# Quantised gated feed-forward, selective state-space mixer, second gated feed-forward

A Trainium2 kernel in raw Bass, and a series of changes to it. Each change is traced through the code, then its result is given.

The kernel works on two sequences in steps of 512 tokens, cut into half-steps in which part A is the first feed-forward, part B the state-space mixer and part C the second feed-forward. A setup phase loads the weights, those of the feed-forwards as integers, turns most of them on PE through a ring of four PSUM banks `q`, and lets Act and DVE copy them out, the feed-forward ones as bf16 and the `in` and `x` ones as fp16 high and low parts. In each half-step PE runs the products in the order of `tensor_order`, Act applies Silu, Exp and Ln and makes the high parts, DVE does the normalisation, convolution and recurrence, and Pool makes low parts and roots. All ordering between engines is by explicit counting semaphores: `q_full` and the entries of `READER` guard the banks, `t_full`, `t_hi` and `t_lo` guard the transposes in `tp`, and others count chunks, turns and half-steps.

## The inputs

The reference program's inputs, by name, type and shape:

~~~text
L0_attn_x: float32 [2, 2048, 256]
L0_attn_in_proj_w: float32 [1024, 256]
L0_attn_conv_w: float32 [512, 1, 4]
L0_attn_conv_b: float32 [512]
L0_attn_x_proj_w: float32 [272, 512]
L0_attn_dt_proj_w: float32 [128, 16]
L0_attn_dt_proj_b: float32 [128]
L0_attn_A_log: float32 [128]
L0_attn_D: float32 [512]
L0_attn_C_proj_w: float32 [512, 128]
L0_attn_out_proj_w: float32 [256, 512]
L0_ffn_w_gate: int32 [768, 256]
L0_ffn_w_up: int32 [768, 256]
L0_ffn_w_down: int32 [256, 768]
~~~

## The kernel

This version passes the check below. Parts that the changes do not touch are left out, as marked.

~~~python
from contextlib import ExitStack
import concourse.bass as bass
from concourse import mybir
P = 128
B, L, D = 2, 2048, 256
TILE = 512
NB = TILE // P
STEPS = L // TILE
KD = D // P
HID = 768
HC = HID // P
INNER = 512
IC = INNER // P
N = 128
RANK = 16
TAPS = 4
EPS = 1e-5
QUANT = 1.0 / 127.0
XS = 256.0
SMALL = 0.0625
F32, F16, BF16, I32 = mybir.dt.float32, mybir.dt.float16, mybir.dt.bfloat16, mybir.dt.int32
U32 = mybir.dt.uint32
ALU = mybir.AluOpType
ACT = mybir.ActivationFunctionType
AX = mybir.AxisListType
RING = 4
SSM_STEPS = 8
LAST = 2 * STEPS
LOOPS = STEPS - 1
def has(part, h):
    return {"A": -1 <= h <= LAST - 2, "B": 0 <= h <= LAST - 1, "C": 1 <= h <= LAST}[part]
def tensor_order(h):
    if h == -1:
        return [("fill", "early", -1), ("turn", "A", -1), ("fill", "up", -1), ("gu0", "A", -1),
                ("gu1", "A", -1), ("turn", "A", 0), ("gu2", "A", -1), ("fill", "down", -1),
                ("fill", "in", -1), ("fill", "delta", -1), ("down", "A", -1), ("fill", "late", -1),
                ("gu0", "A", 0), ("turn", "Bnext", -1)]
    if h == 0:
        steps = [("ix", "B"), ("iz", "B"), ("gu1", "A"), ("gu2", "A"), ("xp", "B"), ("down", "A"), ("cp", "B")]
    else:
        steps = [("ix", "B"), ("turn", "C"), ("iz", "B"), ("gu0", "C"), ("gu1", "C"), ("gu2", "C"),
                 ("xp", "B"), ("turn", "A"), ("down", "C"), ("gu0", "A"), ("gu1", "A"), ("gu2", "A"),
                 ("cp", "B"), ("down", "A")]
    steps += [("out0", "B"), ("out1", "B"), ("turn", "Bnext"), ("out2", "B")]
    return [(what, part, h) for what, part in steps if has("A" if part == "Bnext" else part, h)]
PARTS = [(w, j) for w in "gud" for j in range(HC // 2)]
FILLS = {"early": [(w, j) for j in range(HC // 2 - 1) for w in "gu"],
         "up": [(w, HC // 2 - 1) for w in "gu"],
         "down": [("d", j) for j in range(HC // 2)],
         "in": [("i", j) for j in range(4)],
         "delta": [("dt", 0)],
         "late": [("x", 0), ("c", 0), ("o", 0), ("o", 1), ("t", 0)]}
def plan():
    number, reader, count = {}, {}, dict.fromkeys(("turn", "ffn", "token", "ring", "w_dve", "w_act"), 0)
    def take(family, part, h, n=1):
        number[family, part, h] = count[family]
        count[family] += n
# ... lines 58 to 84 left out
NUMBER, READER = plan()
PER_LOOP = {family: NUMBER[family, part, 3] - NUMBER[family, part, 1]
# ... lines 87 to 90 left out
class Half:
    def __init__(self, h, i=0):
        self.h, self.i = h, i
        self.b, self.f = h % 2, 1 - h % 2
    def has(self, part):
        return has(part, self.h)
    def at(self, first, family):
        return first + PER_LOOP[family] * self.i
    def number(self, family, part, more=0, back=0):
        return self.at(NUMBER[family, part, self.h - back] + more, family)
    def index(self, more=0):
        return self.at(self.h + more, "half")
# ... lines 103 to 106 left out
    def bank(self, key, n):
        at = NUMBER["ring", key, self.h] + n
        return at % RING, at // RING + 1 + PER_LOOP["ring"] // RING * self.i
# ... lines 110 to 118 left out
def macaron(nc, x, in_w, conv_w, conv_b, xp_w, dt_w, dt_b, a_log, d_skip, c_w, out_w, wg, wu, wd, out):
    with ExitStack() as ctx:
        def sb(name, shape, dt=F32):
            return ctx.enter_context(nc.sbuf_tensor(name, shape, dt))
        def psum(name):
            return ctx.enter_context(nc.psum_tensor(name, [P, 512], F32))
        def sem(name):
            return ctx.enter_context(nc.semaphore(name))
        S2 = range(B)
        X = [sb(f"x{s}", [P, NB, D]) for s in S2]
        XPRE = [sb(f"xpre{s}", [P, NB, D]) for s in S2]
        XH = [sb(f"xh{s}", [P, KD, TILE], F16) for s in S2]
        XL = [sb(f"xl{s}", [P, KD, TILE], F16) for s in S2]
        HH = [sb(f"hh{s}", [P, HC, TILE], F16) for s in S2]
        HL = [sb(f"hl{s}", [P, HC, TILE], F16) for s in S2]
        XI = [sb(f"xi{s}", [P, IC, TILE + 4]) for s in S2]
        XC = [sb(f"xc{s}", [P, IC, TILE]) for s in S2]
        SZ = [sb(f"sz{s}", [P, IC, TILE]) for s in S2]
        YU = [sb(f"yu{s}", [P, IC, TILE]) for s in S2]
        HS = [sb(f"hs{s}", [P, TILE]) for s in S2]
        CARRY = sb("carry", [P, B])
        XN = sb("xn", [P, NB, D])
        XCH = sb("xch", [P, IC, TILE], F16)
        XCL = sb("xcl", [P, IC, TILE], F16)
        SG = sb("sg", [P, 2, TILE])
        H = sb("h", [P, 3, TILE])
        SP = sb("sp", [P, TILE])
        DL = sb("dl", [P, TILE])
        DA = sb("da", [P, TILE])
        EX = sb("ex", [P, TILE])
        BM = sb("bm", [P, TILE])
        SER = sb("ser", [P, TILE])
        AB = sb("ab", [P, TILE])
        BB = sb("bb", [P, TILE])
        ST, MV, MN, VO, VI, VE, RS = ({k: sb(f"{name}_{k}", [P, NB, *w]) for k in ("A", "Bnext", "C")}
                                      for name, w in (("st", [6]), ("mv", [3]), ("mn", []), ("vo", []),
                                                      ("vi", []), ("ve", []), ("rs", [])))
        NEGH = sb("negh", [P, NB])
        IDN = sb("idn", [P, P])
        WG2, WG3, WU2, WU3 = (sb(n, [P, KD, HID], BF16) for n in ("wg2", "wg3", "wu2", "wu3"))
        WD2, WD3 = (sb(n, [P, HC, D], BF16) for n in ("wd2", "wd3"))
        WG = sb("wg", [P, KD, HID], BF16)
        WU = sb("wu", [P, KD, HID], BF16)
        WD = sb("wd", [P, HC, D], BF16)
        WIH = sb("wih", [P, KD, 2 * INNER], F16)
        WIL = sb("wil", [P, KD, 2 * INNER], F16)
        WXH = [sb(f"wxh{n}", [P, IC, N], F16) for n in range(2)]
        WXL = [sb(f"wxl{n}", [P, IC, N], F16) for n in range(2)]
        WC = sb("wc", [P, INNER])
        WO = sb("wo", [P, IC, D])
        CW = sb("cw", [P, IC, TAPS])
        CB = sb("cb", [P, IC])
        DS = sb("ds", [P, IC])
        DTB = sb("dtb", [P, 1])
        AL = sb("al", [P, 1])
        A = sb("a", [P, 1])
        NM = sb("nm", [P, 1], I32)
        IA = sb("ia", [P, 1])
        ONE = sb("one", [P, 1])
        SPARE = sb("spare", [1, 5])
        NSM = sb("nsm", [P, 1])
        NA = sb("na", [P, 1])
        WMX = sb("wmx", [P, 2 * HC + KD])
        GUD = slice(0, 2 * HC), slice(2 * HC, 2 * HC + KD)
        OVER = sb("over", [P, 2 * HC + KD])
        FLAG = sb("flag", [1, 2], I32)
        ER = sb("er", [P, 1])
        EK = sb("ek", [P, 1])
        EY = sb("ey", [P, 1])
        E2 = sb("e2", [P, 1], I32)
        HSC = sb("hsc", [P, HC])
        HSM = sb("hsm", [P, HC])
        HSI = sb("hsi", [P, HC])
        RMX = sb("rmx", [P, 2 * IC])
        RSC = sb("rsc", [P, 2 * IC])
        RIV = sb("riv", [P, 2 * IC])
        XSC = sb("xsc", [P, 1])
        CBA = sb("cba", [P, IC])
        XCB = sb("xcb", [P, IC])
        XM = sb("xm", [P, 1])
        XMB = sb("xmb", [P, P])
        XRM = sb("xrm", [P, 2])
        XRS = sb("xrs", [P, 2])
        XRI = sb("xri", [P, 2])
        DTN = sb("dtn", [P, RANK])
        XPD = sb("xpd", [RANK, INNER])
        DTT = sb("dtt", [RANK, N])
        NGI = HH[0][:, :, :].bitcast(I32).rearrange("p c (u f) -> p (c u) f", f=D)
        NUI = HL[0][:, :, :].bitcast(I32).rearrange("p c (u f) -> p (c u) f", f=D)
        NDI = HH[1][:, :, :].bitcast(I32).rearrange("p c t -> p (c t)").rearrange("p (a h) -> p a h", h=HID)
        NG = SZ[0][:, 0:3, :].rearrange("p c (u f) -> p (c u) f", f=D)
        NU = SZ[1][:, 0:3, :].rearrange("p c (u f) -> p (c u) f", f=D)
        ND = YU[0][:, 0:3, :].rearrange("p c t -> p (c t)").rearrange("p (a h) -> p a h", h=HID)
        NI = XC[0][:, :, :].rearrange("p c (u f) -> p (c u) f", f=D)
        NIS = XC[1][:, :, :].rearrange("p c (u f) -> p (c u) f", f=D)
        NX = YU[1][:, 0, :]
        NXS = YU[0][:, 3, :]
        NTS = SZ[0][:, 3, :]
        NC = YU[1][:, 1, :].rearrange("p (m n) -> p m n", n=N)
        NO = YU[1][:, 2:4, :]
# ... lines 219 to 262 left out
        def _(sp):
# ... lines 264 to 269 left out
            sp.dma_start(NI, in_w.rearrange("(c p) f -> p c f", p=P)).then_inc(ld["i"], 16)
            sp.dma_start(NX, xp_w[RANK:RANK + N, :]).then_inc(ld["x"], 16)
            sp.dma_start(XPD[:, :], xp_w[0:RANK, :]).then_inc(ld["dt"], 16)
            sp.dma_start(DTN[:, :], dt_w).then_inc(ld["dt"], 16)
            sp.dma_start(CW[:, :, :], conv_w.rearrange("(m p) o k -> p m (o k)", p=P)).then_inc(ld["small"], 16)
            sp.dma_start(CB[:, :], conv_b.rearrange("(m p) -> p m", p=P), allow_slow_non_contiguous=True).then_inc(ld["small"], 16)
# ... lines 276 to 280 left out
            def half(g):
                if g.has("A") and g.h > 0:
                    sp.wait_ge(res_done, 2 * g.number("token", "A", back=2) + 2)
                    sp.dma_start(XPRE[g.f][:, :, :], xrows(g.f, g.tile("A"))).then_inc(ld_x[g.f], 16)
                if g.has("C"):
                    for j in range(2):
                        blocks = slice(2 * j, 2 * j + 2)
                        sp.wait_ge(res_done, 2 * g.number("token", "C") + j + 1)
                        sp.dma_start(orows(g.f, g.tile("C"))[:, blocks, :], X[g.f][:, blocks, :])\
                            .then_inc(st_y[g.f], 16)
# ... lines 291 to 298 left out
        def _(pool):
# ... lines 300 to 304 left out
            def root(g, k):
                pool.wait_ge(ln_step, 4 * g.number("turn", k) + 4)
                pool.tensor_tensor(RS[k][:, :], VE[k][:, :], NEGH[:, 0:NB], ALU.pow).then_inc(rs_ready, 1)
            pool.wait_ge(negh_ready, 1)
# ... lines 309 to 329 left out
            def half(g):
                if g.h == 0:
                    conv_low(g, (0, 1, 2))
                    hidden_low(g, "A", (0, 1))
                    conv_low(g, (3,))
                    hidden_low(g, "A", range(2, HC))
                if g.has("C"):
                    root(g, "C")
                    if g.has("B"):
                        conv_low(g, (0, 1))
                    hidden_low(g, "C", (0,))
                    if g.has("B"):
                        conv_low(g, (2,))
                    hidden_low(g, "C", (1, 2))
                    if g.has("B"):
                        conv_low(g, (3,))
                    hidden_low(g, "C", (3,))
                if g.has("A") and g.h > 0:
                    root(g, "A")
                if g.has("C"):
                    hidden_low(g, "C", range(HC - 2, HC))
                if g.has("A") and g.h != 0:
                    hidden_low(g, "A")
                if g.has("B"):
                    gate_y(g)
                if g.has("A"):
                    root(g, "Bnext")
# ... lines 357 to 362 left out
            half(Half(LAST))
        @block.scalar
        def _(act):
            for j in range(HC // 2):
                act.dma_start(NUI[:, 2 * j:2 * j + 2, :], wu[2 * P * j:2 * P * (j + 1), :]
                              .rearrange("(c p) f -> p c f", p=P)).then_inc(ld_u[j], 16)
            def table(func, n):
                act.activation(SPARE[:, n:n + 1], ONE[0:1, 0:1], func)
            act.wait_ge(zeroed, 2)
            table(ACT.Silu, 0)
            for j in range(HC // 2):
                for nat, ints, load, cast in ((NG, NGI, ld_g, cast_g), (NU, NUI, ld_u, cast_u)):
                    act.wait_ge(load[j], 16)
                    act.activation(nat[:, 2 * j:2 * j + 2, :], ints[:, 2 * j:2 * j + 2, :], ACT.Copy).then_inc(cast, 1)
            def filled(when, n):
                at = NUMBER["ring", when, -1] + n
                act.wait_ge(q_full[at % RING], at // RING + 1)
                return q[at % RING]
            def fills(when):
                if when == "in":
                    act.wait_ge(dt_turned, 1)
                    act.activation(DTT[:, :], tp[0][0:RANK, 0:N], ACT.Copy).then_inc(dtt_ready, 1)
                for n, (w, j) in enumerate(FILLS[when]):
                    bank = filled(when, n)
                    pair = bank[:, :].rearrange("p (k h) -> p k h", k=2)
                    if w in "gu":
                        act.activation((WG if w == "g" else WU)[:, :, 2 * P * j:2 * P * (j + 1)], pair, ACT.Copy)\
                            .then_inc(w_act, 1)
                    elif w == "d":
                        act.wait_ge(const_ready, 1)
                        act.activation(WD[:, 2 * j, :], bank[:, 0:D], ACT.Copy, scale=HSI[:, 2 * j:2 * j + 1])
                        act.activation(WD[:, 2 * j + 1, :], bank[:, D:2 * D], ACT.Copy,
                                       scale=HSI[:, 2 * j + 1:2 * j + 2]).then_inc(w_act, 1)
                    elif w == "i":
                        act.activation(WIH[:, j // 2, 512 * (j % 2):512 * (j % 2 + 1)], bank[:, :], ACT.Copy)\
                            .then_inc(w_hi, 1)
                    elif w == "dt":
                        act.wait_ge(xrow_ready, 1)
                        act.activation(NXS, NX, ACT.Copy, scale=XRS[:, 0:1]).then_inc(x_scaled, 1)
                        act.wait_ge(xrow_ready, 2)
                        act.activation(NTS, bank[:, :], ACT.Copy, scale=XRS[:, 1:2]).then_inc(w_act, 1)
                    elif w in "xt":
                        act.activation(WXH[int(w == "t")][:, :, :].rearrange("p k n -> p (k n)"), bank[:, :], ACT.Copy)\
                            .then_inc(w_hi, 1)
                    elif w == "c":
                        act.activation(WC[:, :], bank[:, :], ACT.Copy).then_inc(w_act, 1)
                    else:
                        act.activation(WO[:, 2 * j:2 * j + 2, :], pair, ACT.Copy).then_inc(w_act, 1)
            def norm_hi(g, k):
                for kc in range(KD):
                    act.wait_ge(t_full[kc], g.number("turn", k) + 1)
                    act.activation(XH[g.f][:, kc, :], tp[kc][:, :], ACT.Copy, scale=XS).then_inc(t_hi[kc], 1)
            def hidden(g, k, chunks=range(HC + 1)):
                first = HC * NUMBER["ffn", k, g.h]
                for c in chunks:
                    n = HC * g.number("ffn", k) + c
                    if c < HC:
                        bank, uses = g.bank(*g.chunk(k, c))
                        act.wait_ge(q_full[bank], uses)
                        wait(act, h_ready, n - 1)
                        act.activation(SG[:, (first + c) % 2, :], q[bank][:, :], ACT.Silu, scale=QUANT / XS)\
                            .then_inc(sg_ready, 1)
                    if c > 0:
                        act.wait_ge(h_ready, n)
                        act.activation(HH[g.f][:, c - 1, :], H[:, (first + c - 1) % 3, :], ACT.Copy)\
                            .then_inc(hh_ready, 1)
            def conv_in(g):
                wait(act, xi_free, g.index(-1))
                for m in range(IC):
                    bank, uses = g.bank("ixB", m)
                    act.wait_ge(q_full[bank], uses)
                    act.activation(XI[g.b][:, m, TAPS - 1:TAPS - 1 + TILE], q[bank][:, :], ACT.Copy,
                                   scale=RIV[:, m:m + 1]).then_inc(xi_ready, 1)
            def conv_high(g, chunks):
                for m in chunks:
                    act.wait_ge(conv_step, TAPS * (IC * g.index() + m + 1))
                    act.activation(XCH[:, m, :], XC[g.b][:, m, :], ACT.Copy).then_inc(xch_ready, 1)
            def silu_z(g):
                wait(act, yu_ready, IC * g.index(-1))
                for m in range(IC):
                    bank, uses = g.bank("izB", m)
                    act.wait_ge(q_full[bank], uses)
                    act.activation(SZ[g.b][:, m, :], q[bank][:, :], ACT.Silu,
                                   scale=RIV[:, IC + m:IC + m + 1]).then_inc(sz_ready, 1)
            def softplus(g):
                if g.h == 0:
                    act.wait_ge(unscale_ready, 1)
                table(ACT.Exp, 2)
                act.wait_ge(pc_ready, g.index(1))
                act.activation(SP[:, :], SP[:, :], ACT.Exp, scale=XRI[:, 1:2]).then_inc(ep_ready, 1)
                act.wait_ge(ep_ready, g.index(1))
                act.activation(SP[:, :], SP[:, :], ACT.Ln, bias=ONE[:, 0:1]).then_inc(sp_ready, 1)
                table(ACT.Exp, 3)
            def decay(g):
                act.wait_ge(ssm_step, SSM_STEPS * g.index() + 1)
                act.activation(EX[:, :], DL[:, :], ACT.Relu, bias=NSM[:, 0:1], scale=NA[:, 0:1])\
                    .then_inc(ex_ready, 1)
                act.wait_ge(ex_ready, 2 * g.index() + 1)
                act.activation(EX[:, :], EX[:, :], ACT.Exp, scale=-1.0).then_inc(ex_ready, 1)
                table(ACT.Silu, 4)
                bank, uses = g.bank("xpB", 1)
                act.wait_ge(q_full[bank], uses)
                act.activation(BM[:, :], q[bank][:, :], ACT.Copy, scale=IA[:, 0:1]).then_inc(bm_ready, 1)
            def half(g):
                table(ACT.Silu, 1)
                if g.has("B"):
                    conv_in(g)
                if g.has("C"):
                    norm_hi(g, "C")
                if g.has("B"):
                    silu_z(g)
                if g.has("B"):
                    conv_high(g, (0,))
                if g.h == 0:
                    conv_high(g, (1, 2))
                    hidden(g, "A", (2, 3))
                    conv_high(g, (3,))
                    hidden(g, "A", range(4, HC + 1))
                if g.has("C"):
                    hidden(g, "C", (0,))
                    if g.has("B"):
                        conv_high(g, (1,))
                    hidden(g, "C", (1,))
                    if g.has("B"):
                        conv_high(g, (2,))
                    hidden(g, "C", (2, 3))
                    if g.has("B"):
                        conv_high(g, (3,))
                    hidden(g, "C", (4, 5, 6))
                if g.has("B"):
                    softplus(g)
                if g.has("A") and g.h > 0:
                    norm_hi(g, "A")
                if g.h == 0:
                    act.wait_ge(const_ready, 2)
                if g.has("B"):
                    decay(g)
                if g.has("A") and g.h > 0:
                    hidden(g, "A")
                if g.has("A"):
                    norm_hi(g, "Bnext")
            fills("early")
            def scale_rows(blocks):
                act.wait_ge(rows_ready, 1)
                for c in blocks:
                    act.activation(NIS[:, c, :], NI[:, c, :], ACT.Copy, scale=RSC[:, c:c + 1]).then_inc(in_scaled, 1)
            norm_hi(Half(-1), "A")
            fills("up")
# ... lines 511 to 514 left out
            scale_rows(range(2, 4))
            hidden(Half(-1), "A", (5,))
            scale_rows(range(4, 8))
            hidden(Half(-1), "A", (6,))
            fills("down")
            fills("in")
            fills("delta")
            fills("late")
            hidden(Half(0), "A", (0, 1))
            act.wait_ge(zeroed, 2)
            norm_hi(Half(-1), "Bnext")
            half(Half(0))
            with act.Fori(0, LOOPS) as i:
# ... lines 528 to 532 left out
        def _(dve):
            dve.memset(CARRY[:, :], 0.0).then_inc(zeroed, 1)
            dve.memset(NSM[:, :], -SMALL)
            dve.memset(ONE[:, :], 1.0).then_inc(zeroed, 1)
            def stats(g, k, blocks):
                if k == "A":
                    dve.wait_ge(ld_x[g.f], 16 * g.tile("A") + 16)
                else:
                    before = g.number("token", "A") if k == "Bnext" else g.number("token", "B", back=1)
                    dve.wait_ge(res_done, 2 * before + 1 + (blocks[0] > 0))
                src = XPRE[g.f] if k == "A" else X[g.f]
                for b in blocks:
                    ins = dve.bn_stats(ST[k][:, b, :], src[:, b, :])
                if blocks[-1] == NB - 1:
                    ins.then_inc(ln_step, 1)
            def variance(g, k):
                at = 4 * g.number("turn", k)
                dve.wait_ge(ln_step, at + 1)
# ... lines 551 to 561 left out
            def normalize(g, k):
                src = XPRE[g.f] if k == "A" else X[g.f]
                dve.wait_ge(rs_ready, g.number("turn", k, 1))
                for b in range(NB):
                    ins = dve.tensor_scalar(XN[:, b, :], src[:, b, :], MN[k][:, b:b + 1],
# ... lines 567 to 569 left out
            def norm_lo(g, k):
                for kc in range(KD):
                    dve.wait_ge(t_hi[kc], g.number("turn", k, 1))
                    dve.scalar_tensor_tensor(out=XL[g.f][:, kc, :], in0=tp[kc][:, :], scalar=XS,
                                             in1=XH[g.f][:, kc, :], op0=ALU.mult, op1=ALU.subtract)\
                        .then_inc(t_lo[kc], 1)
            def hidden(g, k, chunks):
                for c in chunks:
                    n = HC * g.number("ffn", k) + c
                    first = HC * NUMBER["ffn", k, g.h] + c
                    bank, uses = g.bank(*g.chunk(k, c, 1))
                    dve.wait_ge(q_full[bank], uses)
                    dve.wait_ge(sg_ready, n + 1)
                    wait(dve, hl_ready, n - 2)
                    dve.scalar_tensor_tensor(out=H[:, first % 3, :], in0=SG[:, first % 2, :],
                                             scalar=HSM[:, c:c + 1], in1=q[bank][:, :],
                                             op0=ALU.mult, op1=ALU.mult).then_inc(h_ready, 1)
            def residual(g, k, j, back=0):
# ... lines 588 to 590 left out
                if k == "A":
                    wait(dve, st_y[s], 32 * g.tile("A"))
# ... lines 593 to 614 left out
            def delta_in(g):
                bank, uses = g.bank("xpB", 0)
                dve.wait_ge(q_full[bank], uses)
                dve.tensor_scalar(SP[:, :], q[bank][:, :], DTB[:, 0:1], 0.0, ALU.add, ALU.min)\
                    .then_inc(pc_ready, 1)
            def delta(g):
                dve.wait_ge(sp_ready, g.index(1))
                dve.tensor_scalar(DL[:, :], SP[:, :], 0.001, 0.1, ALU.max, ALU.min).then_inc(ssm_step, 1)
                dve.wait_ge(ssm_step, SSM_STEPS * g.index() + 1)
                dve.tensor_scalar(DA[:, :], DL[:, :], A[:, 0:1], -SMALL, ALU.mult, ALU.max).then_inc(ssm_step, 1)
            def series(g):
                at = SSM_STEPS * g.index()
                dve.wait_ge(ssm_step, at + 2)
# ... lines 628 to 668 left out
            def over(n):
                dve.wait_ge(wmx_ready, n + 1)
                dve.tensor_scalar(OVER[:, GUD[n]], WMX[:, GUD[n]], 256.0, None, ALU.is_gt).then_inc(over_ready, 1)
            def weight_flag(n):
                dve.wait_ge(over_full, n + 1)
                dve.tensor_scalar(OVER[0:1, GUD[n]], dp[0][0:1, GUD[n]], 0.0, None, ALU.add).then_inc(over_ready, 1)
                dve.wait_ge(over_ready, 2 * n + 2)
                with nc.allow_low_precision("a count"):
                    dve.tensor_reduce(FLAG[:, n:n + 1], OVER[0:1, GUD[n]], AX.X, ALU.add).then_inc(flag_ready, 1)
            def flag_value(n):
                dve.wait_ge(flag_ready, n + 1)
                return dve.value_load(FLAG[0:1, n:n + 1], min_val=0, max_val=2 ** 20)
            def hidden_scales():
# ... lines 682 to 686 left out
                chain(dve.tensor_scalar(HSM[:, :], HSC[:, :], QUANT / XS, None, ALU.mult))
                dve.reciprocal(HSI[:, :], HSC[:, :]).then_inc(const_ready, 1)
            def row_scales():
                dve.wait_ge(ld["i"], 16)
# ... lines 691 to 696 left out
                dve.tensor_scalar(RIV[:, :], RIV[:, :], 1.0 / XS, None, ALU.mult).then_inc(rows_ready, 1)
            def decay_rate():
                dve.wait_ge(ld["small"], 80)
                chain(dve.tensor_scalar(ER[:, :], AL[:, :], 87.0, -87.0, ALU.min, ALU.max))
# ... lines 701 to 704 left out
                chain(dve.scalar_tensor_tensor(out=ER[:, :], in0=EK[:, :], scalar=2.12194440e-4, in1=ER[:, :],
                                               op0=ALU.mult, op1=ALU.add))
            def decay_series():
                chain(dve.tensor_scalar(EY[:, :], ER[:, :], 1.0 / 5040, 1.0 / 720, ALU.mult, ALU.add))
                for term in (120, 24, 6, 2, 1, 1):
                    chain(dve.tensor_scalar(EY[:, :], EY[:, :], ER[:, 0:1], 1.0 / term, ALU.mult, ALU.add))
            def decay_finish():
                chain(dve.tensor_scalar(E2[:, :], EK[:, :], 2.0 ** 23, 127 * 2.0 ** 23, ALU.mult, ALU.add))
                chain(dve.tensor_tensor(NA[:, :], EY[:, :], E2[:, :].bitcast(F32), ALU.mult))
                chain(dve.tensor_scalar(A[:, :], NA[:, :], -1.0, None, ALU.mult))
                chain(dve.tensor_scalar(NM[:, :], NA[:, :], 1e-8, None, ALU.is_le))
                chain(dve.tensor_copy(IA[:, :], A[:, :]))
                dve.wait_ge(zeroed, 2)
                chain(dve.copy_predicated(IA[:, :], NM[:, :], ONE[:, :]))
                chain(dve.reciprocal(IA[:, :], IA[:, :]))
                dve.tensor_tensor(IA[:, :], IA[:, :], XRI[:, 0:1], ALU.mult).then_inc(const_ready, 1)
                dve.wait_ge(const_ready, 2)
            def in_proj_low():
                for j in range(4):
# ... lines 724 to 728 left out
            def x_proj_low(n):
                at = NUMBER["ring", "late", -1] + FILLS["late"].index(("xt"[n], 0))
                dve.wait_ge(w_hi, IC + n + 1)
                high, low = (w[n][:, :, :].rearrange("p k n -> p (k n)") for w in (WXH, WXL))
                dve.tensor_tensor(low, q[at % RING][:, :], high, ALU.subtract).then_inc(w_dve, 1)
            def conv_bound():
# ... lines 735 to 742 left out
                dve.tensor_scalar(XMB[:, :], IDN[:, :], 0.0, XM[:, 0:1], ALU.mult, ALU.add).then_inc(xm_ready, 1)
            def conv_scale():
                dve.wait_ge(xm_full, 1)
                chain(dve.tensor_reduce(XSC[:, :], tp[1][:, 0:P], AX.X, ALU.max))
                chain(dve.tensor_scalar(XSC[:, :], XSC[:, :], 1e-12, None, ALU.max))
                chain(dve.reciprocal(XSC[:, :], XSC[:, :]))
                chain(dve.tensor_scalar(XSC[:, :], XSC[:, :], 0.99 * 2.0 ** 15, None, ALU.mult))
                power_of_two(XSC[:, :])
                chain(dve.reciprocal(XM[:, :], XSC[:, :]))
                dve.tensor_scalar(CW[:, :, :], CW[:, :, :], XSC[:, 0:1], None, ALU.mult)
                dve.tensor_scalar(CB[:, :], CB[:, :], XSC[:, 0:1], None, ALU.mult)
                chain(dve.tensor_scalar(DS[:, :], DS[:, :], XM[:, 0:1], None, ALU.mult))
            def x_proj_scale(n):
                if n == 0:
                    dve.wait_ge(ld["x"], 16)
                    rows = NX
                else:
                    at = NUMBER["ring", "delta", -1]
                    dve.wait_ge(q_full[at % RING], at // RING + 1)
                    rows = q[at % RING][:, :]
                at, to = (a[:, n:n + 1] for a in (XRM, XRS))
                chain(dve.tensor_reduce(at, rows, AX.X, ALU.max, apply_absolute_value=True))
                chain(dve.tensor_scalar(at, at, 1e-12, None, ALU.max))
                chain(dve.reciprocal(to, at))
                chain(dve.tensor_scalar(to, to, 512.0, None, ALU.mult))
                dve.tensor_scalar(to.bitcast(U32), to.bitcast(U32), 0x7F800000, None, ALU.bitwise_and)\
                    .then_inc(xrow_ready, 1)
                dve.wait_ge(xrow_ready, n + 1)
            def x_proj_unscale():
                for n in range(2):
# ... lines 773 to 776 left out
            def further_parts(flag, weights):
                with dve.If(flag > 0):
                    for w, j in weights:
                        n = PARTS.index((w, j))
                        w1, w2, w3 = {"g": (WG, WG2, WG3), "u": (WU, WU2, WU3), "d": (WD, WD2, WD3)}[w]
                        dve.wait_ge(parts_full, n + 1)
                        if w == "d":
                            w1, w2, w3 = (a[:, 2 * j:2 * j + 2, :] for a in (w1, w2, w3))
                            rest = SER[:, :].rearrange("p (k h) -> p k h", k=2)
                            for c in range(2):
                                ins = dve.scalar_tensor_tensor(
                                    out=rest[:, c, :], in0=tp[1][:, D * c:D * (c + 1)],
                                    scalar=HSI[:, 2 * j + c:2 * j + c + 1], in1=w1[:, c, :],
                                    op0=ALU.mult, op1=ALU.subtract)
                        else:
                            w1, w2, w3 = (a[:, :, 2 * P * j:2 * P * (j + 1)] for a in (w1, w2, w3))
                            rest = SER[:, :].rearrange("p (k h) -> p k h", k=KD)
                            ins = dve.tensor_tensor(rest, tp[1][:, :].rearrange("p (k h) -> p k h", k=KD), w1,
                                                    ALU.subtract)
                        ins.then_inc(parts_read, 1)
                        dve.wait_ge(parts_read, n + 1)
                        dve.tensor_copy(w2, rest).then_inc(parts_step, 1)
                        dve.wait_ge(parts_step, 2 * n + 1)
                        dve.tensor_tensor(w3, rest, w2, ALU.subtract).then_inc(parts_step, 1)
                        dve.wait_ge(parts_step, 2 * n + 2)
# ... lines 802 to 827 left out
            norm_lo(second, "A")
            hidden(first, "A", (4,))
            hidden(first, "A", (5,))
            dve.wait_ge(ld["d"], 16)
            dve.tensor_reduce(WMX[:, 2 * HC:], NDI, AX.X, ALU.max, apply_absolute_value=True).then_inc(wmx_ready, 1)
            over(1)
            conv_bound()
            weight_flag(1)
            in_proj_low()
            x_proj_scale(0)
            x_proj_scale(1)
            flag = flag_value(1)
            dve.wait_ge(w_act, HC + HC // 2)
            further_parts(flag, [p for p in PARTS if p[0] == "d"])
            for s in S2:
                dve.memset(XI[s][:, :, 0:TAPS - 1], 0.0).then_inc(zeroed, 1)
            dve.wait_ge(zeroed, 4)
            residual(first, "A", 0)
            stats(first, "Bnext", (0, 1))
            residual(first, "A", 1)
            stats(first, "Bnext", (2, 3))
            x_proj_low(0)
            variance(first, "Bnext")
            conv_scale()
            normalize(first, "Bnext")
            x_proj_low(1)
            hidden(second, "A", (0, 1))
            norm_lo(first, "Bnext")
            x_proj_unscale()
            def half(g):
                front, rear = (0, 1), (2, 3)
                B, C, A = g.has("B"), g.has("C"), g.has("A")
# ... lines 860 to 881 left out
                if g.h == 0:
                    decay_rate()
                    hidden(g, "A", (2,))
                if B:
                    conv(g, 3, (1, 0))
                if g.h == 0:
                    hidden(g, "A", (3,))
                    decay_series()
                    hidden(g, "A", (4,))
                    decay_finish()
                    hidden(g, "A", (5,))
                if C:
                    hidden(g, "C", (3,))
                if A and g.h > 0:
                    stats(g, "A", front)
                if C:
                    hidden(g, "C", (4,))
# ... lines 899 to 901 left out
                if C:
                    hidden(g, "C", (5,))
                if A and g.h > 0:
                    normalize(g, "A")
                if B:
                    delta_in(g)
                    delta(g)
                if A and g.h > 0:
                    norm_lo(g, "A")
                if B:
                    series(g)
                if C:
                    residual(g, "C", 0)
                if B:
                    coefficients(g)
                if C and not B:
                    residual(g, "C", 1)
                if B:
# ... lines 920 to 951 left out
        def _(pe):
            pe.wait_ge(idn_ready, 1)
            def turn(dst, src, ident=None):
                return pe.transpose(dst, src, IDN[:, :] if ident is None else ident)
            readers = {"sg": sg_ready, "h": h_ready, "bm": bm_ready, "pc": pc_ready, "ix": xi_ready,
                       "iz": sz_ready, "cp": yu_half, "w_act": w_act, "w_dve": w_dve}
            def turn_weights(bank, w, j):
# ... lines 959 to 969 left out
                return ins
            def fills(when):
                loaded = {"d": (cast_d, 1), "i": (in_scaled, 2 * IC), "x": (x_scaled, 1), "dt": (dtt_ready, 1),
                          "t": (w_act, HC + HC // 2 + 1), "c": (ld["c"], 16), "o": (ld["o"], 16), "g": (cast_g, 0), "u": (cast_u, 0)}
                if when == "in":
                    pe.wait_ge(ld["dt"], 32)
                    pe.wait_ge(t_lo[0], 2)
                    turn(tp[0][0:RANK, 0:N], DTN[:, :]).then_inc(dt_turned, 1)
                for n, (w, j) in enumerate(FILLS[when]):
                    ready, count = loaded[w]
                    pe.wait_ge(ready, count or j + 1)
                    at = NUMBER["ring", when, -1] + n
                    if at >= RING:
                        who, count = READER[at - RING]
                        pe.wait_ge(readers[who], count)
                    if w == "dt":
                        ins = pe.matmul(q[at % RING][:, :], DTT[:, :], XPD[:, :], start=True, stop=True)
                    else:
                        ins = turn_weights(q[at % RING], w, j)
                    ins.then_inc(q_full[at % RING], 1)
            def count_over(n):
                pe.wait_ge(over_ready, 2 * n + 1)
                pe.matmul(dp[0][0:1, GUD[n]], ONE[:, 0:1], OVER[:, GUD[n]], start=True, stop=True)\
                    .then_inc(over_full, 1)
            def flag_value(n):
                pe.wait_ge(flag_ready, n + 1)
                return pe.value_load(FLAG[0:1, n:n + 1], min_val=0, max_val=2 ** 20)
            def further_parts(flag, weights):
                pe.wait_ge(t_lo[1], 2 if weights[0][0] == "d" else 1)
                with pe.If(flag > 0):
                    for w, j in weights:
                        n = PARTS.index((w, j))
                        if n:
                            pe.wait_ge(parts_read, n)
                        turn_weights(tp[1], w, j).then_inc(parts_full, 1)
                    pe.wait_ge(parts_step, 2 * PARTS.index(weights[-1]) + 2)
            def turn_norm(g, k):
                for kc in range(KD):
                    wait(pe, t_lo[kc], g.number("turn", k))
                for b in range(NB):
                    if b % 2 == 0:
                        pe.wait_ge(xn_ready, 2 * g.number("turn", k) + b // 2 + 1)
                    for kc in range(KD):
                        ins = turn(tp[kc][:, P * b:P * (b + 1)], XN[:, b, P * kc:P * (kc + 1)])
# ... lines 1014 to 1043 left out
            def in_proj(g, z):
                for m in range(IC):
                    col = slice(INNER * z + P * m, INNER * z + P * (m + 1))
                    product(g, "izB" if z else "ixB", m,
                            [(w[:, kc, col], part[g.b][:, kc, :])
                             for w, part in ((WIH, XH), (WIL, XH), (WIH, XL)) for kc in range(KD)],
                            waits=split_waits(g, "Bnext", 2 * KD, back=1) if not z and m == 0 else {})
            def x_proj(g):
                ready = {3 * m + 2 * low: ((xch_ready, xcl_ready)[low], IC * g.index() + m + 1)
# ... lines 1053 to 1061 left out
            def onto_tokens(g, k, j, terms, more=(), blocks=(0, 1), waits={}):
# ... lines 1063 to 1069 left out
                if blocks[-1] == 1:
                    ins.then_inc(d_full[j], 1)
            def down(g, k):
                n = HC * g.number("ffn", k)
                waits = {c: (hh_ready, n + c + 1) for c in range(HC)} | \
# ... lines 1075 to 1079 left out
            def out_proj(g, j, blocks):
                onto_tokens(g, "B", j, [(YU[g.b], m, WO) for m in range(IC)], blocks=blocks,
                            waits={m: (yu_ready, IC * g.index() + m + 1) for m in range(IC)})
            def run(steps, this):
                for what, part, h in steps:
                    g = this if h == this.h else Half(h)
                    if what == "fill":
                        fills(part)
                    elif what == "turn":
                        turn_norm(g, part)
                    elif what[:2] == "gu":
                        gate_up(g, part, (2 * int(what[2]), 2 * int(what[2]) + 1))
                    elif what == "down":
                        down(g, part)
                    elif what == "ix":
                        in_proj(g, 0)
                    elif what == "iz":
                        in_proj(g, 1)
                    elif what == "xp":
                        x_proj(g)
                    elif what == "cp":
                        c_proj(g)
                    elif what == "out0":
                        out_proj(g, 0, (0, 1))
                    else:
                        out_proj(g, 1, (int(what[-1]) - 1,))
            def half(g):
                run(tensor_order(g.h), g)
            steps, first = tensor_order(-1), Half(-1)
            products = steps.index(("gu0", "A", -1))
            delta_rows, tokens = steps.index(("fill", "delta", -1)), steps.index(("down", "A", -1))
            run(steps[:products], first)
            count_over(0)
            flag = flag_value(0)
            further_parts(flag, [p for p in PARTS if p[0] != "d"])
            run(steps[products:delta_rows], first)
            count_over(1)
            run(steps[delta_rows:tokens], first)
            flag_down = flag_value(1)
            further_parts(flag_down, [p for p in PARTS if p[0] == "d"])
            pe.wait_ge(xm_ready, 1)
            pe.matmul(tp[1][:, 0:P], XMB[:, :], IDN[:, :], start=True, stop=True).then_inc(xm_full, 1)
            run(steps[tokens:], first)
            half(Half(0))
            with pe.Fori(0, LOOPS) as i:
# ... lines 1125 to 1128 left out
_INS = ['L0_attn_x', 'L0_attn_in_proj_w', 'L0_attn_conv_w', 'L0_attn_conv_b', 'L0_attn_x_proj_w',
        'L0_attn_dt_proj_w', 'L0_attn_dt_proj_b', 'L0_attn_A_log', 'L0_attn_D', 'L0_attn_C_proj_w',
        'L0_attn_out_proj_w', 'L0_ffn_w_gate', 'L0_ffn_w_up', 'L0_ffn_w_down']
_OUTS = [((B, L, D), 'float32')]
def kernel(**inputs):
# ... lines 1134 to 1139 left out
    for name in _INS:
        a = _np.ascontiguousarray(inputs[name])
        arrays[f"in_{name}_dram"] = a
        args.append(nc.dram_tensor(f"in_{name}_dram", a.shape, _mybir.dt.from_np(a.dtype), kind="ExternalInput").ap())
    for i, (shape, dtype) in enumerate(_OUTS):
        dt = _mybir.dt.from_np(_np.dtype(dtype))
        args.append(nc.dram_tensor(f"out_{i}_dram", shape, dt, kind="ExternalOutput").ap())
# ... lines 1147 to 1151 left out
~~~

## The check

Each version is built for the chip and then run in the instruction-level simulator with its race detector on. The run must end, and the outputs must be finite and agree with the reference within bounds. A version can fail by a data race (a PSUM bank conflict among them), a semaphore race, a deadlock, NaN or inf, wrong values, a read of memory that it has not written, or a refusal by the build. The simulator fills memory that was never written with NaN and refuses most reads of bytes that still belong to an earlier tile.

## Change 1, to the kernel above

~~~diff
--- before.py
+++ after.py
@@ -33,8 +33,8 @@
     if h == -1:
         return [("fill", "early", -1), ("turn", "A", -1), ("fill", "up", -1), ("gu0", "A", -1),
                 ("gu1", "A", -1), ("turn", "A", 0), ("gu2", "A", -1), ("fill", "down", -1),
-                ("fill", "in", -1), ("fill", "delta", -1), ("down", "A", -1), ("fill", "late", -1),
-                ("gu0", "A", 0), ("turn", "Bnext", -1)]
+                ("fill", "in", -1), ("down", "A", -1), ("fill", "late", -1), ("gu0", "A", 0),
+                ("turn", "Bnext", -1)]
     if h == 0:
         steps = [("ix", "B"), ("iz", "B"), ("gu1", "A"), ("gu2", "A"), ("xp", "B"), ("down", "A"), ("cp", "B")]
     else:
@@ -47,8 +47,7 @@
 FILLS = {"early": [(w, j) for j in range(HC // 2 - 1) for w in "gu"],
          "up": [(w, HC // 2 - 1) for w in "gu"],
          "down": [("d", j) for j in range(HC // 2)],
-         "in": [("i", j) for j in range(4)],
-         "delta": [("dt", 0)],
+         "in": [("i", j) for j in range(4)] + [("dt", 0)],
          "late": [("x", 0), ("c", 0), ("o", 0), ("o", 1), ("t", 0)]}
 def plan():
     number, reader, count = {}, {}, dict.fromkeys(("turn", "ffn", "token", "ring", "w_dve", "w_act"), 0)
@@ -175,7 +174,6 @@
         NM = sb("nm", [P, 1], I32)
         IA = sb("ia", [P, 1])
         ONE = sb("one", [P, 1])
-        SPARE = sb("spare", [1, 5])
         NSM = sb("nsm", [P, 1])
         NA = sb("na", [P, 1])
         WMX = sb("wmx", [P, 2 * HC + KD])
@@ -366,10 +364,6 @@
             for j in range(HC // 2):
                 act.dma_start(NUI[:, 2 * j:2 * j + 2, :], wu[2 * P * j:2 * P * (j + 1), :]
                               .rearrange("(c p) f -> p c f", p=P)).then_inc(ld_u[j], 16)
-            def table(func, n):
-                act.activation(SPARE[:, n:n + 1], ONE[0:1, 0:1], func)
-            act.wait_ge(zeroed, 2)
-            table(ACT.Silu, 0)
             for j in range(HC // 2):
                 for nat, ints, load, cast in ((NG, NGI, ld_g, cast_g), (NU, NUI, ld_u, cast_u)):
                     act.wait_ge(load[j], 16)
@@ -447,24 +441,20 @@
             def softplus(g):
                 if g.h == 0:
                     act.wait_ge(unscale_ready, 1)
-                table(ACT.Exp, 2)
                 act.wait_ge(pc_ready, g.index(1))
                 act.activation(SP[:, :], SP[:, :], ACT.Exp, scale=XRI[:, 1:2]).then_inc(ep_ready, 1)
                 act.wait_ge(ep_ready, g.index(1))
                 act.activation(SP[:, :], SP[:, :], ACT.Ln, bias=ONE[:, 0:1]).then_inc(sp_ready, 1)
-                table(ACT.Exp, 3)
             def decay(g):
                 act.wait_ge(ssm_step, SSM_STEPS * g.index() + 1)
                 act.activation(EX[:, :], DL[:, :], ACT.Relu, bias=NSM[:, 0:1], scale=NA[:, 0:1])\
                     .then_inc(ex_ready, 1)
                 act.wait_ge(ex_ready, 2 * g.index() + 1)
                 act.activation(EX[:, :], EX[:, :], ACT.Exp, scale=-1.0).then_inc(ex_ready, 1)
-                table(ACT.Silu, 4)
                 bank, uses = g.bank("xpB", 1)
                 act.wait_ge(q_full[bank], uses)
                 act.activation(BM[:, :], q[bank][:, :], ACT.Copy, scale=IA[:, 0:1]).then_inc(bm_ready, 1)
             def half(g):
-                table(ACT.Silu, 1)
                 if g.has("B"):
                     conv_in(g)
                 if g.has("C"):
@@ -475,9 +465,9 @@
                     conv_high(g, (0,))
                 if g.h == 0:
                     conv_high(g, (1, 2))
-                    hidden(g, "A", (2, 3))
+                    hidden(g, "A", (2,))
                     conv_high(g, (3,))
-                    hidden(g, "A", range(4, HC + 1))
+                    hidden(g, "A", range(3, HC + 1))
                 if g.has("C"):
                     hidden(g, "C", (0,))
                     if g.has("B"):
@@ -518,7 +508,6 @@
             hidden(Half(-1), "A", (6,))
             fills("down")
             fills("in")
-            fills("delta")
             fills("late")
             hidden(Half(0), "A", (0, 1))
             act.wait_ge(zeroed, 2)
@@ -757,7 +746,7 @@
                     dve.wait_ge(ld["x"], 16)
                     rows = NX
                 else:
-                    at = NUMBER["ring", "delta", -1]
+                    at = NUMBER["ring", "in", -1] + FILLS["in"].index(("dt", 0))
                     dve.wait_ge(q_full[at % RING], at // RING + 1)
                     rows = q[at % RING][:, :]
                 at, to = (a[:, n:n + 1] for a in (XRM, XRS))
@@ -831,14 +820,15 @@
             dve.wait_ge(ld["d"], 16)
             dve.tensor_reduce(WMX[:, 2 * HC:], NDI, AX.X, ALU.max, apply_absolute_value=True).then_inc(wmx_ready, 1)
             over(1)
+            weight_flag(1)
             conv_bound()
-            weight_flag(1)
             in_proj_low()
             x_proj_scale(0)
             x_proj_scale(1)
             flag = flag_value(1)
             dve.wait_ge(w_act, HC + HC // 2)
             further_parts(flag, [p for p in PARTS if p[0] == "d"])
+            conv_scale()
             for s in S2:
                 dve.memset(XI[s][:, :, 0:TAPS - 1], 0.0).then_inc(zeroed, 1)
             dve.wait_ge(zeroed, 4)
@@ -846,9 +836,8 @@
             stats(first, "Bnext", (0, 1))
             residual(first, "A", 1)
             stats(first, "Bnext", (2, 3))
+            variance(first, "Bnext")
             x_proj_low(0)
-            variance(first, "Bnext")
-            conv_scale()
             normalize(first, "Bnext")
             x_proj_low(1)
             hidden(second, "A", (0, 1))
@@ -885,9 +874,8 @@
                 if B:
                     conv(g, 3, (1, 0))
                 if g.h == 0:
-                    hidden(g, "A", (3,))
                     decay_series()
-                    hidden(g, "A", (4,))
+                    hidden(g, "A", (3, 4))
                     decay_finish()
                     hidden(g, "A", (5,))
                 if C:
@@ -1107,14 +1095,15 @@
                 run(tensor_order(g.h), g)
             steps, first = tensor_order(-1), Half(-1)
             products = steps.index(("gu0", "A", -1))
-            delta_rows, tokens = steps.index(("fill", "delta", -1)), steps.index(("down", "A", -1))
+            down_weights = steps.index(("fill", "down", -1)) + 1
+            tokens = steps.index(("down", "A", -1))
             run(steps[:products], first)
             count_over(0)
             flag = flag_value(0)
             further_parts(flag, [p for p in PARTS if p[0] != "d"])
-            run(steps[products:delta_rows], first)
+            run(steps[products:down_weights], first)
             count_over(1)
-            run(steps[delta_rows:tokens], first)
+            run(steps[down_weights:tokens], first)
             flag_down = flag_value(1)
             further_parts(flag_down, [p for p in PARTS if p[0] == "d"])
             pe.wait_ge(xm_ready, 1)
~~~

The change merges the `dt` fill into `"in"`, drops the `table` activations and `SPARE`, runs `count_over(1)` right after the down fills, and reorders several Act and DVE setup calls. Two things are to be checked: whether the `dt` bank's waits on `dtt_ready`, `w_dve`, `q_full` and `xrow_ready` can all be met in the new order, and whether `conv_scale` reads `tp[1]` between `xm_full` and the `Bnext` transposes.

PE's `fills("in")` turns `DTN` first and raises `dt_turned`; Act's `fills("in")` opens on that and raises `dtt_ready` to 1. Four `("i", j)` entries follow, so with `RING = 4` the fifth, `dt`, takes the bank of `("i", 0)`, whose DVE reader counts in `w_dve`. DVE reaches `in_proj_low` once `weight_flag(1)` sees `over_full` at 2. `count_over(1)` now precedes `fills("in")` and needs `over_ready` 3: one from `over(0)`, one from `weight_flag(0)`, one from `over(1)`. Once `in_proj_low` has read the bank, the `dt` matmul raises its `q_full`. `x_proj_scale(0)` and `x_proj_scale(1)` give `xrow_ready` 1 and 2 without Act's `dt` step, so every wait is met.

`conv_scale` waits for `xm_full`; PE's matmul for it needs `xm_ready` from `conv_bound` and the "d" parts, all earlier on DVE. The next writes of `tp[1]` are the `Bnext` transposes, which read the `XN` that `normalize(first, "Bnext")` writes. That stands after `conv_scale` on DVE, a strict FIFO queue in the Trainium skill's page "PSUM — Partial Sum Buffer". The read falls between the two.

Verdict: it passes the check.

Result: the version passed the check.

## Change 2, on top of change 1

~~~diff
--- before.py
+++ after.py
@@ -874,10 +874,8 @@
                 if B:
                     conv(g, 3, (1, 0))
                 if g.h == 0:
-                    decay_series()
-                    hidden(g, "A", (3, 4))
-                    decay_finish()
-                    hidden(g, "A", (5,))
+                    hidden(g, "A", (3, 4, 5))
+                    decay_rate()
                 if C:
                     hidden(g, "C", (3,))
                 if A and g.h > 0:
@@ -894,10 +892,9 @@
                 if B:
                     delta_in(g)
                     delta(g)
+                    series(g)
                 if A and g.h > 0:
                     norm_lo(g, "A")
-                if B:
-                    series(g)
                 if C:
                     residual(g, "C", 0)
                 if B:
~~~

The change replaces DVE's `decay_series` and `decay_finish` calls in `half` by a `decay_rate` call after `hidden(g, "A", (3, 4, 5))`, and moves `series` ahead of `norm_lo(g, "A")`. Two things are to be checked: whether `series` can finish without work that itself needs `norm_lo(g, "A")`, and whether `const_ready` reaches 2 with `A`, `NA` and `IA` written before Act and DVE use them.

`series` opens with `dve.wait_ge(ssm_step, at + 2)`, and both counts come from `delta`, directly ahead of it on DVE. In half 0, the first half that runs `series`, the guard `if A and g.h > 0` is false, so `norm_lo(g, "A")` is not called and the move changes nothing there.

`decay_finish` writes `NA`, then `A` from `NA`, then `IA`, and its last product raises `const_ready` to 2; `hidden_scales` gave 1. After the change neither `decay_series` nor `decay_finish` is called, and the second `decay_rate()` only works towards `ER` again. In half 0, `delta_in` raises `pc_ready`, Act's `softplus` answers with `sp_ready`, and `delta` writes `DL`. Its next instruction, `dve.tensor_scalar(DA[:, :], DL[:, :], A[:, 0:1], -SMALL, ALU.mult, ALU.max)`, reads `A`, which nothing has written.

There is a second fault: Act's `act.wait_ge(const_ready, 2)` can never pass with the count at 1. It stands after `softplus`, so `sp_ready` has already been raised and DVE still proceeds. The unwritten `A` is read first.

Verdict: it reads memory that it has not written, or goes out of bounds.

Result: the version read memory that it had not written, or went out of bounds.

~~~text
RuntimeError: Attempt to read data for sbuf tensor a (id: 87) accessed memory that's uninitialized
~~~

## Change 3, to the kernel above

~~~diff
--- before.py
+++ after.py
@@ -1107,14 +1107,13 @@
                 run(tensor_order(g.h), g)
             steps, first = tensor_order(-1), Half(-1)
             products = steps.index(("gu0", "A", -1))
-            delta_rows, tokens = steps.index(("fill", "delta", -1)), steps.index(("down", "A", -1))
+            tokens = steps.index(("down", "A", -1))
             run(steps[:products], first)
             count_over(0)
             flag = flag_value(0)
             further_parts(flag, [p for p in PARTS if p[0] != "d"])
-            run(steps[products:delta_rows], first)
+            run(steps[products:tokens], first)
             count_over(1)
-            run(steps[delta_rows:tokens], first)
             flag_down = flag_value(1)
             further_parts(flag_down, [p for p in PARTS if p[0] == "d"])
             pe.wait_ge(xm_ready, 1)
~~~

The change makes PE run the `"delta"` fill before `count_over(1)` instead of after it. Two things are to be checked: whether the `"delta"` fill's wait for its bank's reader in `in_proj_low` can be met before `count_over(1)` raises `over_full` for `weight_flag(1)`, and whether `dp[0]` holds the count until DVE has read it, ahead of the `down` products.

The `"delta"` fill follows the four entries of `FILLS["in"]` in `tensor_order(-1)`, and `RING` is 4, so it reuses the bank of `("i", 0)`. PE waits for that bank's reader, `in_proj_low` on DVE, at `pe.wait_ge(readers[who], count)`. DVE's program has `over(1)`, `conv_bound()`, `weight_flag(1)`, then `in_proj_low()`. `weight_flag(1)` opens with `dve.wait_ge(over_full, n + 1)`, a wait for 2. `count_over(0)` supplied 1; the other comes from the matmul of `count_over(1)`, which PE now reaches only after `run(steps[products:tokens], first)`, a range that holds the `"delta"` fill.

So DVE stands in `weight_flag(1)` with `over_full` at 1 until PE passes the `"delta"` fill. PE stands in that fill until `in_proj_low` has read the bank, and `in_proj_low` lies behind `weight_flag(1)`. The circle is closed.

The count itself goes to columns 12 and 13 of `dp[0]`. `down` follows `flag_value(1)`, which waits for `flag_ready` 2, raised after DVE's read. That order holds but is never reached.

Verdict: it deadlocks.

Result: the version deadlocked.

~~~text
DeadlockException: Deadlock detected!
simulate(): machine quiescent with 35 timeline(s) still parked — deadlock:
  core 0 I-1421: parked on SemWait { wait: SyncWait { sync_type: semaphore, id: 124, ant_name: Some("over_full"), wait_mode: sem_ge_imm, wait_value: Some(2), wait_reg: None }, receive_overhead_ns: 7 }
  core 0 I-1423: parked on DeviceAcquire { device: Engine { engine: DVE, component: WAIT_STAGE }, role: OTHER, parts: DeviceParts { mask: 65535, mode: 0 } }
  core 0 I-1425: parked on DeviceAcquire { device: Engine { engine: DVE, component: WAIT_STAGE }, role: OTHER, parts: DeviceParts { mask: 65535, mode: 0 } }
  core 0 I-1427: parked on DeviceAcquire { device: Engine { engine: DVE, component: WAIT_STAGE }, role: OTHER, parts: DeviceParts { mask: 65535, mode: 0 } }
[cut]
~~~
